# A change to a kernel

A Trainium2 kernel in raw Bass. Each change is traced through the code before it is run; then its result is given, and at the end why.

## The inputs

From the reference program:

~~~python
kernel_name = 'mk_prb_d1_jaxref_r2_9d93a5'
~~~

The reference program's inputs, by name, type and shape:

~~~text
L0_attn_x: float32 [2, 4096, 512]
L0_attn_A_ssm: float32 [512, 16]
L0_attn_B_ssm: float32 [512, 16]
L0_attn_C_ssm: float32 [512, 16]
L0_attn_D_ssm: float32 [512]
L0_attn_scale1: float32 [512]
L0_attn_scale2: float32 [512]
L0_attn_w1: float32 [512, 2048]
L0_attn_b1: float32 [2048]
L0_attn_w2: float32 [2048, 512]
L0_attn_b2: float32 [512]
L0_ffn_w_gate: float32 [1408, 512]
L0_ffn_w_up: float32 [1408, 512]
L0_ffn_w_down: float32 [512, 1408]
~~~

## The kernel

This version passes the check below. Parts that the changes do not touch are left out, as marked.

~~~python
from contextlib import ExitStack
import concourse.bass as bass
from concourse import mybir
ALU = mybir.AluOpType
ACT = mybir.ActivationFunctionType
F32 = mybir.dt.float32
F32R = mybir.dt.float32r
I32 = mybir.dt.int32
AX = mybir.AxisListType.X
P = 128
TOK = 8192
NT = TOK // P
D = 512
KD = D // P
FI = 1408
# ... lines 16 to 18 left out
NF = FI // P
LAG = 3
NP = NT // 2
NW = NP // 2 * NF + LAG
NV = 32
NB = NT // 4
SW = 1
K0 = 11
UW0 = 66
S0 = 99
# ... lines 29 to 36 left out
def first(n):
    return NF * (n // 2) + LAG * (n % 2)
def last(n):
# ... lines 40 to 52 stand in the diff
    JOBS.append(("h", _s - 1))
    if _s in SIDE:
        JOBS.append(SIDE[_s])
JOF = {job: m for m, job in enumerate(JOBS)}
# ... lines 57 to 71 stand in the diff
        return (4, 6)[m % 2]
    return 4 if m < MSSM and JOBS[m][0] == "h" else None
BEFORE = [max((q for q in range(m) if magnitude_bank(q) == magnitude_bank(m)), default=None) for m in range(len(JOBS))]
PLAN = [("bn", t) for t in range(NT)] + [("uw", t) for t in range(NT)]
LOADAT = {p: n for n, p in enumerate(PLAN)}
LATER = PLAN[4:]
ROOTS = [(0, 4), (4, 8), (8, 12), (12, 16)] + [(t, t + 8) for t in range(16, NT, 8)]
def rooted(t):
    return [lo <= t < hi for lo, hi in ROOTS].index(True) + 1
def plan_slice(s):
    def upto(s):
        if s < UW0:
# ... lines 84 to 90 stand in the diff
    b, f = n // 16, n % 16
    if b:
        return [(4 * (b + 1) + (f - 2) // 3, (f - 2) % 3)] if 2 <= f < 14 else []
    steps = [(4 + (f - 5) // 3, 2)] if f in (5, 8, 11, 14) else []
    if 2 <= f < 14 and (f - 2) % 3 < 2:
        steps.append((4 + (f - 2) // 3, (f - 2) % 3))
    return steps
def job_width(m):
    kind, i = JOBS[m]
    if kind == "h":
        return 2 * P * len(pairs(i))
    return CW[(i - 22) // 4] if kind == "w" and i >= 22 else 512
def build(nc, x, A, B, C, Dv, sc1, sc2, w1, b1, w2, b2, wg, wu, wd, cst, out):
    xt = x.rearrange("b (c t) d -> (b c) t d", t=P)
    ot = out.rearrange("b (c t) d -> (b c) t d", t=P)
    r_U = nc.dram_tensor("r_U", [32, P, NT, 16], F32, kind="Internal").ap()
    r_Y = nc.dram_tensor("r_Y", [16, P, P * 16], F32, kind="Internal").ap()
    r_Z = nc.dram_tensor("r_Z", [NT, P, D], F32, kind="Internal").ap()
# ... lines 109 to 114 stand in the diff
            return c.enter_context(nc.sbuf_tensor(name, shape, dt))
        def sem(name):
            return ctx.enter_context(nc.semaphore(name))
        def sems(name, n):
            return [sem(f"{name}{i}") for i in range(n)]
        bank = [ctx.enter_context(nc.psum_tensor(f"bank{i}", [P, 512], F32)) for i in range(8)]
        GB, UB_, DNB, SSB = bank[0], bank[1], [bank[i] for i in (2, 3, 5, 6)], [bank[4], bank[7]]
        VB = bank[7]
# ... lines 123 to 128 left out
        a128 = sbt(ctx, "a128", [P, 2 * NV])
        actx = ExitStack()
        Wd = [sbt(actx, f"Wd{h}", [P, 11, D], F32R) for h in range(2)]
        Wg, Wu = [], []
# ... lines 133 to 139 stand in the diff
        qs = sbt(actx, "qs", [P, 4, 2, 32])
        HT = [sbt(actx, f"HT{h}", [P, 2, 512], F32R) for h in range(2)]
        sg = sbt(actx, "sg", [P, 512])
        st6 = sbt(actx, "st6", [P, 2, 6])
        pctx = ExitStack()
        px = sbt(pctx, "px", [P, 4, D])
        kctx = ExitStack()
# ... lines 147 to 158 left out
        sctx = ExitStack()
# ... lines 160 to 179 left out
        xl1 = sbt(mctx, "xl1", [P, D])
        yl1 = sbt(mctx, "yl1", [P, D])
        for f in (8, 9, 10, 0, 1, 2, 3, 4, 5, 6, 7):
            piece(f)
        G2 = [sbt(mctx, f"G2{h}", [P, 2, D], F32R) for h in range(2)]
        gf = sbt(mctx, "gf", [P, 2, D])
        hT1 = [sbt(mctx, f"hT1{h}", [P, KD, D], F32R) for h in range(2)]
        zx1 = sbt(mctx, "zx1", [P, 4, D])
        sbt(mctx, "pad", [P, (base_ssm - nc.sbuf_base) // 4])
        hT0 = [sbt(mctx, f"hT0{h}", [P, KD, D], F32R) for h in range(2)]
        zx0 = sbt(mctx, "zx0", [P, 4, D])
        xl0 = sbt(mctx, "xl0", [P, D])
        yl0 = sbt(mctx, "yl0", [P, D])
        zl = sbt(mctx, "zl", [P, D])
        b2r = sbt(mctx, "b2r", [P, D])
        vec = sbt(mctx, "vec", [P, 20])
        rs2 = sbt(mctx, "rs2", [P, 2, 4])
        hT = [[hT0[h], hT1[h]] for h in range(2)]
        zx, xl, yl = [zx0, zx1], [xl0, xl1], [yl0, yl1]
        PB, ACC = [bank[7], bank[4]], bank[0:4]
# ... lines 200 to 205 stand in the diff
            sem("g"), sem("gu"), sem("sg"), sem("hm"), sem("t2"), sem("hh"), sem("hl"))
        s_dn, s_z = sem("dn"), sem("z")
        s_bn, s_ba, s_rs, s_rb, s_nb, s_uw = sem("bn"), sem("ba"), sem("rs"), sem("rb"), sem("nb"), sem("uw")
        s_kd, s_ka, s_kE, s_kC, s_kK = sem("kd"), sem("ka"), sem("kE"), sem("kC"), sem("kK")
        s_kR, s_kT, s_kV = sem("kR"), sem("kT"), sem("kV")
        s_uc, s_e, s_scan, s_sb, s_y, s_yo, s_sz = (
            sem("uc"), sem("e"), sem("scan"), sem("sb"), sem("y"), sem("yo"), sem("sz"))
        s_whi, s_wlo, s_xn, s_x1, s_sq, s_r2, s_hs0 = (
            sem("whi"), sem("wlo"), sem("xn"), sem("x1"), sem("sq"), sem("r2"), sem("hs0"))
        s_hs, s_hhi, s_hlo, s_zx0, s_zx1 = sem("hs"), sem("hhi"), sem("hlo"), sem("zx0"), sem("zx1")
        s_w1, s_gl, s_ghi, s_glo, s_w2, s_acc, s_o = (
            sem("w1"), sem("gl"), sem("ghi"), sem("glo"), sem("w2"), sem("acc"), sem("o"))
        d_cs, d_kin, d_xin, d_px = sem("d_cs"), sems("d_kin", 6), sems("d_xin", 4), sems("d_px", 4)
        d_rs, d_a128, d_rW, d_rK = sem("d_rs"), sem("d_a128"), sems("d_rW", 2), sem("d_rK")
        d_rV, d_uo = sem("d_rV"), sems("d_uo", 2)
# ... lines 221 to 226 stand in the diff
        def before(t):
            return t - 1 if 1 <= t <= 4 else t - 2 if t >= 6 else None
# ... lines 229 to 233 left out
        def w_src(i):
            if i < 22:
                return (wg, wu)[i % 2][i // 2 * P:(i // 2 + 1) * P, :]
            c, r = (i - 22) // 4, (i - 22) % 4
            return wd[r * P:(r + 1) * P, CO[c]:CO[c] + CW[c]]
        def job_dst(m):
            kind, i = JOBS[m]
# ... lines 241 to 246 stand in the diff
        def magnitudes(m):
# ... lines 248 to 268 stand in the diff
                kind, i = JOBS[m - 2]
                if kind == "h":
# ... lines 271 to 279 left out
        def sync_program(e):
            def load_w(m):
                if m >= NJ or HEAD[m][0] == "h":
                    return
                kind, i = HEAD[m]
                n = job_width(m)
                if m >= 4:
                    e.wait_ge(s_pa, m - 3)
                e.dma_start(xin[:, m % 4, 0:n], w_src(i) if kind == "w" else xt[i]).then_inc(d_xin[NLOAD[m] % 4], 16)
            def px_load(n):
                if n >= len(PLAN):
                    return
                if n >= 4:
                    kind, t = PLAN[n - 4]
                    e.wait_ge(s_bn if kind == "bn" else s_uw, t + 1)
                e.dma_start(px[:, n % 4], xt[PLAN[n][1]]).then_inc(d_px[n % 4], 16)
            def kernel_w_out(i):
                g, n = i // 4, 4 * (i % 4)
                e.wait_ge(s_kE, 4 * i + 4)
                e.dma_start(r_W[g * P:(g + 1) * P, n * P:(n + 4) * P].rearrange("p (n k) -> p n k", k=P),
                            kE[:, 4 * (i % 2):4 * (i % 2) + 4, 0:P]).then_inc(d_rW[i % 2], 16)
            def kernel_v_out(g):
                e.wait_ge(s_kV, 4 * g + 4)
                e.dma_start(r_V[:, g * P * NST:(g + 1) * P * NST], kV[:].rearrange("p d n -> p (d n)")
                            ).then_inc(d_rV, 16)
            def kernel_row(g):
                e.wait_ge(s_kR, g + 1)
                e.dma_start(r_K[g * P:(g + 1) * P], kR[:]).then_inc(d_rK, 16)
# ... lines 308 to 328 left out
            def v_load(v):
                for h in range(2):
# ... lines 331 to 335 left out
                    for i in range(2):
                        e.dma_start(sV[:, h, :, i], bass.AP(r_V.tensor, NST * (first_channel(v, h) + 16 * i),
                                                            [[D * NST, P], [NST, 4], [1, NST]])).then_inc(d_sV[h], 16)
            def tw_load(v):
# ... lines 340 to 343 left out
                for h in range(2):
                    for i in range(2):
                        e.dma_start(sT[:, h, i], bass.AP(r_K.tensor, 256 * (first_channel(v, h) + 16 * i),
                                                         [[1, P], [256, 4], [1, P]])).then_inc(d_sT[h], 16)
                    for q in range(4):
                        e.dma_start(sW[32 * q:32 * q + 32, h, q % 2],
                                    bass.AP(r_W.tensor, NST * P * (first_channel(v, h) + q),
# ... lines 351 to 359 stand in the diff
                else:
                    e.wait_ge(s_pa, NJ)
                e.dma_start(xin[:, 2 + t % 2], xt[t]).then_inc(d_xr[t % 2], 16)
            def z_out(t):
                e.wait_ge(s_z, t + 1)
                e.dma_start(r_Z[t], xin[:, 2 + t % 2]).then_inc(d_zo[t % 2], 16)
            def ssm_done():
                e.wait_ge(s_y, NV)
                e.wait_ge(s_yo, 2 * NV)
                e.wait_ge(d_sYo, 16 * 16)
                e.wait_ge(s_sb, 2 * NV)
                e.wait_ge(s_uc, 32)
                e.wait_ge(s_scan, 2 * NV)
            def vectors():
                ssm_done()
                e.dma_start(b2r[:], bass.AP(b2.tensor, 0, [[0, P], [1, D]])).then_inc(d_cv[0], 16)
# ... lines 376 to 379 left out
            def w_load(f):
                if f < 11:
                    e.wait_ge(s_gu, NW - 10 + f)
# ... lines 383 to 387 left out
            def pre_load(t):
# ... lines 389 to 395 left out
                e.dma_start(xl[k][:], xt[t]).then_inc(d_xl[t % 2], 16)
                if p is not None:
                    e.wait_ge(s_sq, p + 1)
                for i in range(2):
                    e.dma_start(yl[k][:].rearrange("p (g i k) -> p g i k", i=2, k=16)[:, :, i],
                                bass.AP(r_Y.tensor, (64 * i + t) * P * 16, [[16, P], [P * P * 16, 16], [1, 16]])
# ... lines 402 to 407 left out
            def prepare(t, part):
# ... lines 409 to 412 left out
                if part == 2:
                    if t < 4:
                        pre_load(t + 1)
                    elif t < NT - 2:
# ... lines 417 to 422 stand in the diff
                        z_out(2 * n + 1)
                    if s == (last(n - 1) + 4 if n else NF):
                        residual_load(2 * n)
                        residual_load(2 * n + 1)
                for n in plan_slice(s):
# ... lines 428 to 444 stand in the diff
                    tw_load(0)
                    u_load(1)
                if 0 <= k < 2 * NV:
                    v = k // 2
                    if k % 2 == 0 and v + 2 < NV:
                        u_load(v + 2)
                    if k % 2:
                        if v + 1 < NV:
                            v_load(v + 1)
                            tw_load(v + 1)
# ... lines 455 to 462 stand in the diff
            load_w(1)
            px_load(2)
# ... lines 465 to 467 left out
            for m in range(NJ):
                load_w(m + 3)
                if m == 20:
                    for n in range(4, 7):
                        px_load(n)
                    for n, par in enumerate((A, B, C)):
                        e.dma_start(kA[:, n], par.rearrange("(g p) n -> p g n", p=P)).then_inc(d_kin[n], 16)
                    e.dma_start(kv[:, 0], col(Dv), allow_slow_non_contiguous=True).then_inc(d_kin[3], 16)
# ... lines 476 to 481 stand in the diff
                    vectors()
                    pre_load(0)
# ... lines 484 to 493 left out
            for n in range(2, 16 * NB + 2):
# ... lines 495 to 506 left out
        def tensor_program(e):
            def turn(m):
                nk = job_width(m) // P
                for k in range(nk):
                    if k == 0:
                        e.wait_ge(s_ph, m + 1)
                        if TPOS[m] == 1:
                            e.wait_ge(d_cs, 16)
                        elif m < NJ and TPOS[m] >= 3:
# ... lines 516 to 528 stand in the diff
                        ins.then_inc(s_tr, 1)
            def minus_high(m):
                nk = job_width(m) // P
                e.wait_ge(s_hi, TPOS[m])
                if TPOS[m] == 1:
                    e.wait_ge(s_ni, 1)
                e.matmul(turned(m).rearrange("p (k c) -> p k c", c=P), nI[:], job_dst(m)[0], start=False, stop=True,
                         skip_group_check=True
                         ).then_inc(s_ng, 1)
            def gu_half(w, bi, part=range(KD)):
                f, n = w % NF, 2 * P * len(pairs(w))
                W, bk = ((Wg[f], GB), (Wu[f], UB_))[bi]
                for k in part:
# ... lines 542 to 550 stand in the diff
                                       start=(k == 0 and p_ == 0), stop=(k == KD - 1 and p_ == 2))
                        if k == KD - 1 and p_ == 2:
                            ins.then_inc((s_g, s_gu)[bi], 1)
            def down(w, part=None):
                f = w % NF
                tiles = [2 * n + j for n in pairs(w) for j in range(2)]
                for a, t in enumerate(tiles):
                    if part is not None and a != part:
                        continue
                    n = t // 2
                    for p_, (hh, wh) in enumerate(PASSES):
                        if a == 0 and p_ == 0:
                            e.wait_ge(s_hl, w + 1)
                            e.wait_ge(s_lo, max(TPOS[JOF["w", 22 + 4 * (f // 4) + r]] for r in range(4)))
                        if w == first(n) and n >= 2 and p_ == 0:
                            e.wait_ge(s_z, 2 * (n - 2) + t % 2 + 1)
                        if w == LAG and t % 4 == 2 and p_ == 0:
                            e.wait_ge(s_lo, NTH)
                            e.wait_ge(s_q, NJ)
                        ins = e.matmul(DNB[t % 4][:], HT[hh][:, w % 2, a * P:(a + 1) * P], Wd[wh][:, f, :],
                                       start=(w == first(n) and p_ == 0), stop=(w == last(n) and p_ == 2))
                        if a == len(tiles) - 1 and p_ == 2:
                            ins.then_inc(s_dn, 1)
            def kernel_turn(j):
                e.wait_ge(s_kC, j + 1)
                if j % 4 == 0 and j:
                    e.wait_ge(s_kV, j // 4)
                elif j == 0:
                    e.wait_ge(s_lo, NTH)
                e.matmul(VB[:, j % 4 * P:(j % 4 + 1) * P], kC[:, j % 4], ident, is_transpose=True, start=True, stop=True
                         ).then_inc(s_kT, 1)
            def ssm_states(v):
                e.wait_ge(s_uc, v + 1)
                if v:
# ... lines 585 to 591 stand in the diff
                    for q in range(4):
                        ins = e.matmul(SSB[0][32 * q:32 * q + 32, P * h:P * h + P],
                                       sV[:, h, q].rearrange("p i n -> p (i n)"), sUc[:, v % 2, :, 4 * h + q, :],
                                       start=True, stop=True, skip_group_check=True)
                    ins.then_inc(s_e, 1)
            def ssm_outputs(v):
                if v:
                    e.wait_ge(s_yo, 2 * v)
# ... lines 600 to 620 left out
                ins.then_inc(s_y, 1)
            def window(s):
                k = s - S0
# ... lines 624 to 630 stand in the diff
                if s >= NW:
                    mlp1(s - NW)
                if 2 <= s <= NW:
                    down(s - 2)
                if 0 <= k < 2 * NV and k % 2 == 0:
                    ssm_states(k // 2)
                j = tap_pair(s - 1)
                if j is not None:
                    kernel_turn(j)
                    kernel_turn(j + 1)
            def h_turn(t):
                X = xl[slot(t)]
                T = bank[7] if t < 4 else [bank[5], bank[6]][t % 2]
                e.wait_ge(s_hs0, t + 1)
                if t == 0:
                    e.wait_ge(s_yo, 2 * NV)
                elif t < 4:
                    e.wait_ge(s_hlo, t)
                elif t < 6:
# ... lines 650 to 656 left out
            def mlp1(n):
# ... lines 658 to 665 left out
                if n == 1:
                    e.wait_ge(s_yo, 2 * NV)
# ... lines 668 to 709 left out
        def vector_program(e):
# ... lines 711 to 737 left out
            def h_mult(w):
                n = job_width(JOF["h", w])
                e.wait_ge(s_sg, w + 1)
                e.wait_ge(s_gu, w + 1)
                e.tensor_tensor(sg[:, 0:n], UB_[:, 0:n], sg[:, 0:n], ALU.mult).then_inc(s_hm, 1)
            def h_rows(w):
                m = JOF["h", w]
                n = job_width(m)
                wait_qa(e, m)
                e.wait_ge(s_hm, w + 1)
                e.transpose(qa[:, m % 4, 0:n], sg[:, 0:n]).then_inc(s_src, 1)
            def h_back(w):
                m = JOF["h", w]
                n = job_width(m)
                e.wait_ge(s_ph, m + 1)
                e.transpose(qb[:, m % 2, 0:n], qa[:, m % 4, 0:n]).then_inc(s_t2, 1)
            def x_norm(m, slot_, wait):
                i = JOBS[m][1]
                wait()
                e.wait_ge(s_rb, rooted(i))
                wait_qa(e, m)
                e.tensor_scalar(qa[:, m % 4], xin[:, slot_], mv[:, i, 0:1], rst[:, i // 8, 0, i % 8:i % 8 + 1],
                                ALU.subtract, ALU.mult).then_inc(s_src, 1)
            def biggest(m):
                n = job_width(m)
                s_ = qs[:, m % 4, 0, 0:n // 16]
# ... lines 764 to 771 stand in the diff
                    e.wait_ge(s_ph, m - 3)
                e.tensor_reduce(s_, blk(job_in(m)), AX, ALU.max, apply_absolute_value=True).then_inc(s_mx, 1)
            def inverse(m):
                nb = job_width(m) // 16
                e.wait_ge(s_sc, m + 1)
                e.reciprocal(qs[:, m % 4, 1, 0:nb], qs[:, m % 4, 0, 0:nb]).then_inc(s_rc, 1)
            def front(m):
                s_ = qs[:, m % 4, 0, 0:job_width(m) // 16]
# ... lines 780 to 783 left out
            def mid_a(m):
                Aa, Bb = qa[:, m % 4, 0:job_width(m)], magnitudes(m)
                e.wait_ge(s_ab, m + 1)
                e.scalar_tensor_tensor(Aa, Bb, FLOOR, Aa, ALU.max, ALU.add).then_inc(s_t, 1)
            def mid_b(m):
                n = job_width(m)
                Aa, Bb = qa[:, m % 4, 0:n], magnitudes(m)
                e.wait_ge(s_t, m + 1)
                if magnitude_bank(m) is not None:
                    wait_qb(e, m)
                e.scalar_tensor_tensor(qb[:, m % 2, 0:n], Bb, FLOOR, Aa, ALU.max, ALU.subtract).then_inc(s_q, 1)
            def low(m):
                nk = job_width(m) // P
                hi, lo = job_dst(m)
# ... lines 798 to 803 stand in the diff
                if t >= 2:
                    e.wait_ge(s_ba, t - 1)
# ... lines 806 to 808 left out
            def batch_rsqrt(r):
                lo, hi = ROOTS[r]
                b, w = lo // 8, hi - lo
                v = rtmp[:, 0].rearrange("p (a c) -> p a c", a=2)[:, :, 0:w]
                t = rtmp[:, 1].rearrange("p (a c) -> p a c", a=2)[:, :, 0:w]
                var = mv[:, lo:hi, 1]
                def var_eps():
                    e.wait_ge(s_ba, hi)
# ... lines 817 to 872 left out
            def z_add(t):
                e.wait_ge(s_dn, last(t // 2) + 1)
                e.wait_ge(d_xr[t % 2], 16 * (t // 2 + 1))
                e.tensor_tensor(xin[:, 2 + t % 2], DNB[t % 4][:], xin[:, 2 + t % 2], ALU.add).then_inc(s_z, 1)
            todo = []
            def window(s):
                k = s - S0
                h, x_ = h_job(s), side(s)
# ... lines 881 to 888 stand in the diff
                    ssm_scan(k // 2, 0)
                for n in range(NP):
                    if s == last(n) + 3:
                        z_add(2 * n)
                        z_add(2 * n + 1)
                for n in plan_slice(s):
                    kind, t = LATER[n]
                    if kind == "bn":
# ... lines 897 to 905 stand in the diff
                    prepare((s - PRE0) // 3 - 1, 2)
                if outputs:
                    ssm_scan(k // 2, 1)
                if fronted is not None:
                    mid_a(fronted)
                    mid_b(fronted)
                mid_a(h)
                mid_b(h)
# ... lines 914 to 922 stand in the diff
                for r in range(2):
                    n = 2 * f + r
                    hi, lo = Wp[f][0][:, r], Wp[f][1][:, r]
                    e.wait_ge(s_whi, n + 1)
                    e.tensor_tensor(lo, Wr[f][:, r], hi.bitcast(F32), ALU.subtract).then_inc(s_wlo, 1)
            def tile_add(t):
                X, Y = xl[slot(t)][:], yl[slot(t)][:]
                e.wait_ge(d_xl[t % 2], 16 * (t // 2 + 1))
                e.tensor_scalar(X, X, mv[:, t, 0:1], rst[:, t // 8, 0, t % 8:t % 8 + 1], ALU.subtract, ALU.mult
# ... lines 932 to 935 left out
            def tile_root(t):
# ... lines 937 to 939 left out
                e.tensor_scalar(vv, ss, 1.0 / D, 1e-6, ALU.mult, ALU.add).then_inc(s_r2, 1)
                n_rs[1] += 1
                for step in rsqrt(1, s_r2, vv, yy, tt):
# ... lines 943 to 977 left out
            for m in range(NJ + 2):
                if m < NJ:
                    if HEAD[m][0] == "x":
                        x_norm(m, m % 4, lambda: e.wait_ge(d_xin[NLOAD[m] % 4], 16 * (NLOAD[m] // 4 + 1)))
# ... lines 982 to 1004 left out
            for n in range(2, 16 * NB + 2):
# ... lines 1006 to 1011 left out
                if n < 16 * NB:
# ... lines 1013 to 1017 left out
        def scalar_program(e):
            def magnitude(m):
                n = job_width(m)
                e.wait_ge(s_pa, m + 1)
                if magnitude_bank(m) is None:
                    wait_qb(e, m)
                elif BEFORE[m] is not None:
# ... lines 1025 to 1038 stand in the diff
                    e.wait_ge(s_rc, m + 1)
                    e.activation(r_, r_, ACT.Copy, scale=SHRINK).then_inc(s_rw, 1)
            def low(m):
                e.wait_ge(s_ng, TPOS[m])
                e.activation(job_dst(m)[1], turned(m).rearrange("p (k c) -> p k c", c=P), ACT.Copy).then_inc(s_lo, 1)
            def h_high(w):
                m = JOF["h", w]
                n = job_width(m)
                e.wait_ge(s_t2, w + 1)
                if w >= 2:
                    e.wait_ge(s_dn, w - 1)
                e.activation(HT[0][:, w % 2, 0:n], qb[:, m % 2, 0:n], ACT.Copy).then_inc(s_hh, 1)
            def silu(w):
                n = 2 * P * len(pairs(w))
                e.wait_ge(s_g, w + 1)
                if w >= 1:
                    e.wait_ge(s_src, NSOURCE[JOF["h", w - 1]])
                e.activation(sg[:, 0:n], GB[:, 0:n], ACT.Silu).then_inc(s_sg, 1)
# ... lines 1057 to 1083 left out
            def kernel_v(i):
# ... lines 1085 to 1088 left out
                e.activation(kV[:].rearrange("p d n -> p n d")[:, n:n + 4], VB[:].rearrange("p (n d) -> p n d", d=P),
                             ACT.Copy).then_inc(s_kV, 1)
# ... lines 1091 to 1108 left out
            def ssm_inputs(v):
# ... lines 1110 to 1112 left out
                e.activation(sUc[:, v % 2].rearrange("p i c k -> p k (i c)"), sU[:], ACT.Copy).then_inc(s_uc, 1)
            def ssm_result(v):
# ... lines 1115 to 1117 left out
                to = sY[:].rearrange("p t (j h r b) -> p j r h b t", j=2, h=2, r=2, b=2)
                for r in range(2):
                    e.activation(to[:, v % 2, r], SSB[r][:].rearrange("p (h b t) -> p h b t", h=2, b=2)[:, :, :, ::-1],
# ... lines 1121 to 1130 stand in the diff
                    silu(s)
                if s in (K0 - 3, K0 - 2):
                    kernel_heads(s - K0 + 3)
                if s - 2 in TAPS[1::2]:
                    kernel_v(TAPS.index(s - 2) // 2)
                j = tap_pair(s)
                if j is not None:
# ... lines 1138 to 1144 left out
                if 0 <= k < 2 * NV - 2 and k % 2 == 0:
                    ssm_inputs(k // 2 + 1)
                if side(s) is not None:
                    magnitude(side(s))
                if 0 <= k < 2 * NV and k % 2:
                    ssm_result(k // 2)
            def w_high(f):
                for r in range(2):
                    if r == 0:
                        e.wait_ge(d_wl[f], 32)
                    e.activation(Wp[f][0][:, r], Wr[f][:, r], ACT.Copy).then_inc(s_whi, 1)
# ... lines 1156 to 1193 left out
            e.activation(nI[:], ident, ACT.Copy, scale=-1.0).then_inc(s_ni, 1)
# ... lines 1195 to 1221 left out
        def gpsimd_program(e):
# ... lines 1223 to 1226 left out
            def scaled(m):
                kind, i = JOBS[m]
                n = job_width(m)
                e.wait_ge(s_rc, m + 1)
                if kind == "w" and m >= NJ:
                    r_ = qs[:, m % 4, 1, 0:n // 16]
                    e.tensor_scalar(r_, r_, SHRINK, None, ALU.mult).then_inc(s_rw, 1)
                if kind == "w":
                    e.wait_ge(s_rw, NWEIGHT[m])
                    wait_qa(e, m)
                e.tensor_tensor(blk(qa[:, m % 4, 0:n]), blk(job_in(m)), bc(qs[:, m % 4, 1, 0:n // 16], n // 16),
                                ALU.mult).then_inc(s_pa, 1)
            def dequant(m):
                n = job_width(m)
                e.wait_ge(s_q, m + 1)
                e.tensor_tensor(blk(qa[:, m % 4, 0:n]), blk(qb[:, m % 2, 0:n]), bc(qs[:, m % 4, 0, 0:n // 16], n // 16),
                                ALU.mult).then_inc(s_ph, 1)
            def h_low(w):
                m = JOF["h", w]
                n = job_width(m)
# ... lines 1247 to 1252 stand in the diff
                e.wait_ge(s_kC, j + 1)
                if n == 0:
# ... lines 1255 to 1275 left out
            def window(s):
                k = s - S0
                h, x_, fronted = h_job(s), side(s), side(s - 1)
# ... lines 1279 to 1281 left out
                if 0 <= k < 2 * NV and k % 2:
                    ssm_mask(k // 2, 0)
                    ssm_mask(k // 2, 1)
# ... lines 1285 to 1290 stand in the diff
                    kernel_sum(j + 1)
                if k == -2:
# ... lines 1293 to 1296 left out
                if x_ is not None:
                    scaled(x_)
            def tile_z(t):
# ... lines 1300 to 1306 left out
                elif t == 4:
# ... lines 1308 to 1336 left out
        def _(e):
            sync_program(e)
        @block.tensor
        def _(e):
            tensor_program(e)
        @block.vector
        def _(e):
            vector_program(e)
        @block.scalar
        def _(e):
            scalar_program(e)
        @block.gpsimd
        def _(e):
# ... lines 1350 to 1364 left out
def kernel(**inputs):
# ... lines 1366 to 1371 left out
    for name in _INS + ["constants"]:
        a = _np.ascontiguousarray(constants() if name == "constants" else inputs[name])
        arrays[f"in_{name}_dram"] = a
        args.append(nc.dram_tensor(f"in_{name}_dram", a.shape, _mybir.dt.from_np(a.dtype), kind="ExternalInput").ap())
    shape = tuple(inputs["L0_attn_x"].shape)
    args.append(nc.dram_tensor("out_0_dram", shape, F32, kind="ExternalOutput").ap())
# ... lines 1378 to 1380 left out
~~~

## The check

Each version is built for the chip and then run in the instruction-level simulator with its race detector on. The run must end, and the outputs must be finite and agree with the reference within bounds. A version can fail by a data race, a semaphore race, a deadlock, NaN or inf, wrong values, a read of memory that it has not written, or a refusal by the build. The simulator fills memory that was never written with NaN and refuses most reads of bytes that still belong to an earlier tile.

## Change 1, to the kernel above

~~~diff
--- before.py
+++ after.py
@@ -40,13 +40,15 @@
     return first(n) + NF - 1
 def pairs(w):
     return sorted((n for n in range(NP) if first(n) <= w <= last(n)), key=lambda n: n % 3)
-HEAD = ([("w", i) for i in range(14)] + [("x", 0), ("x", 1)] + [("w", i) for i in range(14, 28)]
+HEAD = ([("w", i) for i in range(14)] + [("x", 0), ("x", 1)] + [("w", i) for i in range(14, 29)]
         + [("x", 2), ("x", 3)])
 NJ = len(HEAD)
-SIDE = {w - 27: ("w", w) for w in range(28, 34)}
-SIDE.update({7: ("x", 4), 8: ("x", 5), NF - 1: ("x", 6), NF: ("x", 7)})
-SIDE.update({NF * i + o: ("x", 4 * i + j) for i in range(2, NB) for o, j in ((-7, 0), (-4, 1), (-2, 2), (-1, 3))})
+SIDE = {1: ("w", 29), 2: ("w", 30), 3: ("w", 31), 4: ("w", 32), 5: ("x", 4), 6: ("w", 33), 7: ("x", 5), 8: ("x", 6),
+        10: ("x", 7)}
+SIDE.update({NF * i + o: ("x", 4 * i + j) for i in range(2, NB) for o, j in ((-9, 0), (-7, 1), (-3, 2), (-2, 3))})
 SIDES = [SIDE[s] for s in sorted(SIDE)]
+PLACE = [q % 2 if q < 6 else (q + 1) % 2 for q in range(len(SIDES))]
+EARLIER = [max((p for p in range(q) if PLACE[p] == PLACE[q]), default=None) for q in range(len(SIDES))]
 SWIN = {job: s for s, job in SIDE.items()}
 JOBS = list(HEAD)
 for _s in range(SW, NW + 1):
@@ -57,15 +59,15 @@
 NWEIGHT = [sum(k == "w" for k, _ in JOBS[:m + 1]) for m in range(len(JOBS))]
 NSOURCE = [m + 1 - NWEIGHT[m] for m in range(len(JOBS))]
 NLOAD = [sum(k != "h" for k, _ in HEAD[:m]) for m in range(NJ)]
-TURNS = [m for m, (k, _) in enumerate(JOBS) if k != "h"]
+TURNS = [m for m, (k, _) in enumerate(JOBS) if k == "w" or m < NJ and k == "x"]
+XTURNS = [m for m, (k, _) in enumerate(JOBS) if k == "x" and m >= NJ]
+XPOS = {m: n + 1 for n, m in enumerate(XTURNS)}
 TPOS = {m: n + 1 for n, m in enumerate(TURNS)}
 NTH = sum(m < NJ for m in TURNS)
 def side(s):
     return JOF[SIDE[s]] if s in SIDE else None
 def h_job(s):
     return JOF["h", s - 1] if SW <= s <= NW else None
-def in_gate(s):
-    return s < UW0 - 1 or S0 - 1 <= s <= S0 + 2 * NV
 MSSM = JOF["h", S0 - 4]
 def magnitude_bank(m):
     if m < NJ:
@@ -84,7 +86,7 @@
             return 0 if s < SW else min(s, 4) if s < 8 else min(s - 3, NT - 4)
         return NT - 4 + min(NT, 2 * (s - UW0 + 1))
     return range(upto(s - 1) if s else 0, max(upto(s), upto(s - 1) if s else 0))
-TAPS = [s for s in range(K0, S0) if s - 2 not in SIDE][0:32]
+TAPS = [s for s in range(K0, S0) if s - 3 not in SIDE][0:32]
 def tap_pair(s):
     return 2 * TAPS.index(s) if s in TAPS else None
 def mlp_steps(n):
@@ -109,6 +111,7 @@
     r_K = nc.dram_tensor("r_K", [D, 256], F32, kind="Internal").ap()
     r_W = nc.dram_tensor("r_W", [D, NST * P], F32, kind="Internal").ap()
     r_V = nc.dram_tensor("r_V", [P, D * NST], F32, kind="Internal").ap()
+    r_X = nc.dram_tensor("r_X", [2, P, D], F32, kind="Internal").ap()
     r_s = nc.dram_tensor("r_s", [D * NST], F32, kind="Internal").ap()
     with ExitStack() as ctx:
         def sbt(c, name, shape, dt=F32):
@@ -133,7 +136,10 @@
         for f in range(NF):
             Wg.append([sbt(actx, f"Wg{f}{h}", [P, KD, P], F32R) for h in range(2)])
             Wu.append([sbt(actx, f"Wu{f}{h}", [P, KD, P], F32R) for h in range(2)])
-        XT = [sbt(actx, f"XT{h}", [P, 3, KD, 2 * P], F32R) for h in range(2)]
+        XT = [sbt(actx, "XT0", [P, 3, KD, 2 * P], F32R)]
+        with ExitStack() as wctx:
+            XW = sbt(wctx, "XW", [P, 3, KD, 2 * P])
+        XT.append(sbt(actx, "XT1", [P, 3, KD, 2 * P], F32R))
         xin = sbt(actx, "xin", [P, 4, 512])
         qa = sbt(actx, "qa", [P, 4, 512])
         qb = sbt(actx, "qb", [P, 2, 512])
@@ -200,6 +206,7 @@
         mctx.close()
         s_mx, s_sc, s_rc, s_rw, s_pa, s_ab = sem("mx"), sem("sc"), sem("rc"), sem("rw"), sem("pa"), sem("ab")
         s_ni = sem("ni")
+        s_xt, s_xh, s_xlo = sem("xt"), sem("xh"), sem("xlo")
         s_t, s_q, s_ph, s_src, s_tr, s_hi, s_ng, s_lo = (
             sem("t"), sem("q"), sem("ph"), sem("src"), sem("tr"), sem("hi"), sem("ng"), sem("lo"))
         s_g, s_gu, s_sg, s_hm, s_t2, s_hh, s_hl = (
@@ -221,6 +228,7 @@
         d_sU, d_sV, d_sW, d_sT, d_sYo = sem("d_sU"), sems("d_sV", 2), sems("d_sW", 2), sems("d_sT", 2), sem("d_sYo")
         d_xs, d_xr, d_zo, d_cv, d_wl = (
             sems("d_xs", 2), sems("d_xr", 2), sems("d_zo", 2), sems("d_cv", 3), sems("d_wl", 16))
+        d_so, d_xb = sems("d_so", 2), sems("d_xb", 2)
         d_xl, d_yl, d_zl, d_oo = sems("d_xl", 2), sems("d_yl", 2), sem("d_zl"), sems("d_oo", 8)
         def slot(t):
             return 0 if t < 4 else t % 2
@@ -241,6 +249,9 @@
             if kind == "w":
                 return w_dst(i)
             return [h[:, i // 2 % 3, :, i % 2 * P:(i % 2 + 1) * P] for h in XT]
+        def whole(m):
+            i = JOBS[m][1]
+            return XW[:, i // 2 % 3, :, i % 2 * P:(i % 2 + 1) * P]
         def inputs(h, w, k):
             u = [n % 3 for n in pairs(w)]
             return XT[h][:, u[0], k, :] if len(u) == 1 else XT[h][:, u[0]:u[1] + 1:u[1] - u[0], k, :]
@@ -248,21 +259,27 @@
             b = magnitude_bank(m)
             return (qb[:, m % 2] if b is None else bank[b])[:, 0:job_width(m)]
         def turned(m):
-            if m < NJ:
-                b = bank[(5, 7)[TPOS[m] % 2]]
-            else:
-                s = SWIN[JOBS[m]] + 2
-                b = GB if in_gate(s) else bank[7] if s < S0 else bank[4]
-            return b[:, 0:job_width(m)]
+            return (bank[(5, 7)[TPOS[m] % 2]] if m < NJ else GB)[:, 0:job_width(m)]
+        def place(m):
+            return PLACE[SIDES.index(JOBS[m])]
+        def loads(m):
+            return PLACE[:SIDES.index(JOBS[m]) + 1].count(place(m))
+        def returns(m):
+            return sum(place(p) == place(m) for p in XTURNS[:XPOS[m]])
         def job_in(m):
             n = job_width(m)
             if JOBS[m][0] != "w":
                 return qa[:, m % 4, 0:n]
-            return xin[:, m % 4 if m < NJ else SIDES.index(JOBS[m]) % 2, 0:n]
+            return xin[:, m % 4 if m < NJ else place(m), 0:n]
         def wait_qa(e, m):
             if m >= 4:
                 kind, i = JOBS[m - 4]
-                e.wait_ge(s_t2 if kind == "h" else s_tr, i + 1 if kind == "h" else TPOS[m - 4])
+                if kind == "h":
+                    e.wait_ge(s_t2, i + 1)
+                elif m - 4 in TPOS:
+                    e.wait_ge(s_tr, TPOS[m - 4])
+                else:
+                    e.wait_ge(d_so[XPOS[m - 4] % 2], 16 * ((XPOS[m - 4] + 1) // 2))
         def wait_qb(e, m):
             if m >= 2:
                 e.wait_ge(s_ph, m - 1)
@@ -351,9 +368,27 @@
                                             [[16 * NST * P, 2], [P, NST], [1, P]])).then_inc(d_sW[h], 16)
             def side_load(q):
                 kind, i = SIDES[q]
-                e.wait_ge(s_pa, NJ if q < 2 else JOF[SIDES[q - 2]] + 1)
-                e.dma_start(xin[:, q % 2, 0:job_width(JOF[SIDES[q]])], w_src(i) if kind == "w" else xt[i]
-                            ).then_inc(d_xs[q % 2], 16)
+                p = EARLIER[q]
+                if p is None:
+                    e.wait_ge(s_pa, NJ)
+                elif SIDES[p][0] == "w":
+                    e.wait_ge(s_pa, JOF[SIDES[p]] + 1)
+                else:
+                    e.wait_ge(s_xt, XPOS[JOF[SIDES[p]]])
+                e.dma_start(xin[:, PLACE[q], 0:job_width(JOF[SIDES[q]])], w_src(i) if kind == "w" else xt[i]
+                            ).then_inc(d_xs[PLACE[q]], 16)
+            def tile_out(m):
+                n = XPOS[m]
+                e.wait_ge(s_ph, m + 1)
+                e.dma_start(r_X[n % 2], qa[:, m % 4]).then_inc(d_so[n % 2], 16)
+            def tile_back(m):
+                n = XPOS[m]
+                e.wait_ge(d_so[n % 2], 16 * ((n + 1) // 2))
+                e.wait_ge(s_pa, m + 1)
+                for q in range(4):
+                    e.dma_start(xin[32 * q:32 * q + 32, place(m)].rearrange("p (k r i) -> p k r i", k=KD, r=4),
+                                bass.AP(r_X.tensor, n % 2 * P * D + 32 * q, [[D, 32], [P, KD], [32 * D, 4], [1, 32]])
+                                ).then_inc(d_xb[place(m)], 16)
             def residual_load(t):
                 if t >= 2:
                     e.wait_ge(d_zo[t % 2], 16 * (t // 2))
@@ -417,6 +452,15 @@
                         pre_load(t + 2)
             def window(s):
                 k = s - S0
+                if side(s - 2) in XPOS:
+                    tile_back(side(s - 2))
+                for i in range(16):
+                    if s == TAPS[2 * i + 1] + 2:
+                        kernel_w_out(i)
+                    if i % 4 == 3 and s == TAPS[2 * i + 1] + 2:
+                        kernel_row(i // 4)
+                    if i % 4 == 3 and s == TAPS[2 * i + 1] + 3:
+                        kernel_v_out(i // 4)
                 for n in range(NP):
                     if s == last(n) + 3:
                         z_out(2 * n)
@@ -428,17 +472,13 @@
                     px_load(LOADAT[LATER[n]] + 3)
                     if LATER[n][0] == "uw":
                         u_out(LATER[n][1])
+                if side(s - 1) in XPOS:
+                    tile_out(side(s - 1))
                 if -40 <= k < -8:
                     decay_load(k + 40)
                 if s == K0:
                     e.wait_ge(s_ka, 3)
                     e.dma_start(r_s.rearrange("(g p n) -> p g n", p=P, n=NST), ks[:, A8]).then_inc(d_rs, 16)
-                for i in range(16):
-                    if s == TAPS[2 * i + 1] + 2:
-                        kernel_w_out(i)
-                    if i % 4 == 3 and s == TAPS[2 * i + 1] + 3:
-                        kernel_row(i // 4)
-                        kernel_v_out(i // 4)
                 if s == S0 - 2:
                     u_load(0)
                     v_load(0)
@@ -455,8 +495,9 @@
                         if v % 2:
                             e.wait_ge(s_yo, 2 * v + 2)
                             e.dma_start(r_Y[v // 2], sY[:].rearrange("p t k -> p (t k)")).then_inc(d_sYo, 16)
-                if s in SIDE and SIDES.index(SIDE[s]) + 1 < len(SIDES):
-                    side_load(SIDES.index(SIDE[s]) + 1)
+                for q, p in enumerate(EARLIER):
+                    if p is not None and s == SWIN[SIDES[p]] + (3 if SIDES[p][0] == "x" else 0):
+                        side_load(q)
             load_w(0)
             px_load(0)
             px_load(1)
@@ -476,6 +517,7 @@
                     e.dma_start(kv[:, 1], col(sc1), allow_slow_non_contiguous=True).then_inc(d_kin[4], 16)
                     e.dma_start(kI[:], cst[:, C_IOTA:C_N]).then_inc(d_kin[5], 16)
             side_load(0)
+            side_load(1)
             for s in range(SW, NW + 1):
                 window(s)
                 if s == PRE0 - 1:
@@ -516,13 +558,7 @@
                             e.wait_ge(s_lo, TPOS[m] - 2)
                         if m >= NJ:
                             e.wait_ge(s_lo, TPOS[m] - 1)
-                            s = SWIN[JOBS[m]] + 2
-                            if in_gate(s):
-                                e.wait_ge(s_sg, s + 1)
-                            elif s > S0:
-                                e.wait_ge(s_yo, 2 * NV)
-                            else:
-                                e.wait_ge(s_kV, 16)
+                            e.wait_ge(s_sg, SWIN[JOBS[m]] + 3)
                     ins = e.matmul(turned(m)[:, k * P:(k + 1) * P], qa[:, m % 4, k * P:(k + 1) * P], ident,
                                    is_transpose=True, start=(k == 0 or m >= NJ), stop=(m >= NJ or k == nk - 1))
                     if k == nk - 1:
@@ -542,9 +578,11 @@
                     for p_, (xh, wh) in enumerate(PASSES):
                         if k == 0 and p_ == 0:
                             needs = [JOF["w", 2 * f + bi]] + [JOF["x", 2 * p + j] for p in pairs(w) for j in range(2)]
-                            if in_gate(w - 1) and w - 3 in SIDE:
+                            if side(w - 3) in TPOS:
                                 needs.append(side(w - 3))
-                            e.wait_ge(s_lo, max(TPOS[m] for m in needs))
+                            e.wait_ge(s_lo, max(TPOS[m] for m in needs if m in TPOS))
+                            if max(needs) in XPOS:
+                                e.wait_ge(s_xlo, max(XPOS[m] for m in needs if m in XPOS))
                             if w >= 1:
                                 e.wait_ge((s_sg, s_hm)[bi], w)
                         ins = e.matmul(bk[:, 0:n], W[wh][:, k, :], inputs(xh, w, k),
@@ -585,7 +623,6 @@
                     e.wait_ge(s_yo, 2 * v)
                 else:
                     e.wait_ge(s_q, MSSM)
-                    e.wait_ge(s_lo, max(TPOS[side(w)] for w in SIDE if w + 2 < S0 - 1))
                     e.wait_ge(s_kV, 16)
                 for h in range(2):
                     e.wait_ge(d_sV[h], 32 * (v + 1))
@@ -624,7 +661,7 @@
                 if s < NW:
                     gu_half(s, 0)
                     gu_half(s, 1)
-                if side(s - 2) is not None:
+                if side(s - 2) in TPOS:
                     turn(side(s - 2))
                 if 0 <= k < 2 * NV and k % 2:
                     ssm_outputs(k // 2)
@@ -764,8 +801,7 @@
                 if JOBS[m][0] == "w" and m < NJ:
                     e.wait_ge(d_xin[NLOAD[m] % 4], 16 * (NLOAD[m] // 4 + 1))
                 elif JOBS[m][0] == "w":
-                    q = SIDES.index(JOBS[m])
-                    e.wait_ge(d_xs[q % 2], 16 * (q // 2 + 1))
+                    e.wait_ge(d_xs[place(m)], 16 * loads(m))
                 else:
                     e.wait_ge(s_src, NSOURCE[m])
                 if m >= 4:
@@ -798,6 +834,12 @@
                 tin = turned(m).rearrange("p (k c) -> p k c", c=P)
                 e.wait_ge(s_hi, TPOS[m])
                 e.tensor_tensor(lo, tin, hi.bitcast(F32), ALU.subtract).then_inc(s_lo, 1)
+            def x_turn(m):
+                n = JOBS[m][1] // 2
+                e.wait_ge(d_xb[place(m)], 64 * returns(m))
+                if n >= 3:
+                    e.wait_ge(s_gu, last(n - 3) + 1)
+                e.transpose(whole(m), xin[:, place(m)].rearrange("p (k c) -> p k c", c=P)).then_inc(s_xt, 1)
             def stats(t):
                 n = LOADAT["bn", t]
                 e.wait_ge(d_px[n % 4], 16 * (n // 4 + 1))
@@ -881,8 +923,10 @@
                 fronted, low_x = side(s - 1), side(s - 3)
                 outputs = 0 <= k < 2 * NV and k % 2
                 h_mult(s - 1)
-                if low_x is not None:
+                if low_x in TPOS:
                     low(low_x)
+                elif low_x is not None:
+                    x_turn(low_x)
                 h_rows(s - 1)
                 front(h)
                 if outputs:
@@ -897,9 +941,9 @@
                         stats(t)
                     if kind == "bn" and t + 1 == ROOTS[rooted(t) - 1][1]:
                         todo.extend(batch_rsqrt(rooted(t) - 1))
-                for step in todo[0:3]:
+                for step in todo[0:6 if s < 14 else 3]:
                     step()
-                del todo[0:3]
+                del todo[0:6 if s < 14 else 3]
                 if PRE0 <= s < PRE0 + 12 and (s - PRE0) % 3 == 1:
                     prepare((s - PRE0) // 3, 1)
                 if PRE0 + 3 <= s < PRE0 + 15 and (s - PRE0) % 3 == 0:
@@ -914,9 +958,8 @@
                 if s in (K0 - 2, K0 - 1):
                     kernel_heads(s - K0 + 2)
                 if x_ is not None:
-                    q = SIDES.index(SIDE[s])
                     if SIDE[s][0] == "x":
-                        x_norm(x_, q % 2, lambda: e.wait_ge(d_xs[q % 2], 16 * (q // 2 + 1)))
+                        x_norm(x_, place(x_), lambda: e.wait_ge(d_xs[place(x_)], 16 * loads(x_)))
                     front(x_)
                 h_back(s - 1)
             def w_low(f):
@@ -1025,14 +1068,13 @@
                     e.wait_ge(s_q, BEFORE[m] + 1)
                 e.activation(magnitudes(m), qa[:, m % 4, 0:n], ACT.Abs, scale=BIG).then_inc(s_ab, 1)
             def high(m):
-                kind, i = JOBS[m]
-                nk = job_width(m) // P
                 hi, _ = job_dst(m)
                 tin = turned(m).rearrange("p (k c) -> p k c", c=P)
                 e.wait_ge(s_tr, TPOS[m])
-                if kind == "x" and i >= 6:
-                    e.wait_ge(s_gu, last(i // 2 - 3) + 1)
                 e.activation(hi, tin, ACT.Copy).then_inc(s_hi, 1)
+            def x_high(m):
+                e.wait_ge(s_xt, XPOS[m])
+                e.activation(job_dst(m)[0], whole(m), ACT.Copy).then_inc(s_xh, 1)
             def weight_inverse(m):
                 if HEAD[m][0] == "w":
                     r_ = qs[:, m % 4, 1, 0:job_width(m) // 16]
@@ -1121,10 +1163,12 @@
                                  ACT.Copy).then_inc(s_yo, 1)
             def window(s):
                 k = s - S0
-                if side(s - 3) is not None:
+                if side(s - 3) in TPOS:
                     high(side(s - 3))
                 if s - 2 >= SW - 1:
                     h_high(s - 2)
+                if side(s - 3) in XPOS:
+                    x_high(side(s - 3))
                 if h_job(s) is not None:
                     magnitude(h_job(s))
                 if s < NW:
@@ -1247,6 +1291,10 @@
                 hi, lo = [h[:, w % 2, 0:n] for h in HT]
                 e.wait_ge(s_hh, w + 1)
                 e.tensor_tensor(lo, qb[:, m % 2, 0:n], hi.bitcast(F32), ALU.subtract).then_inc(s_hl, 1)
+            def x_low(m):
+                hi, lo = job_dst(m)
+                e.wait_ge(s_xh, XPOS[m])
+                e.tensor_tensor(lo, whole(m), hi.bitcast(F32), ALU.subtract).then_inc(s_xlo, 1)
             def kernel_sum(j):
                 g, n = j // NST, j % NST
                 row, tap = kR[:, 0:P], kC[:, j % 4]
@@ -1285,6 +1333,8 @@
                 if fronted is not None:
                     dequant(fronted)
                 dequant(h)
+                if side(s - 3) in XPOS:
+                    x_low(side(s - 3))
                 j = tap_pair(s - 1)
                 if j is not None:
                     kernel_sum(j)
~~~

### Trace

1. The hunks in order.
- HEAD gains weight 28, so NJ goes from 32 to 33. SIDE windows move. PLACE and EARLIER are new.
- TURNS drops the x jobs after the head. XTURNS and XPOS are new. `in_gate` goes.
- TAPS skips s-3 instead of s-2. DRAM `r_X` [2,P,D] is new. XW takes the bytes of XT1.
- New semaphores are s_xt, s_xh, s_xlo, d_so[2] and d_xb[2].
- `turned` is GB for every side weight. `job_in` and `wait_qa` change.
- Sync: `side_load`, `tile_out`, `tile_back`, the tap stores moved to the window's front, `side_load(1)`.
- Tensor: turn and gate waits, and one s_lo wait dropped in `ssm_states`.
- Vector: `x_turn`, and six root steps per window before 14. Scalar: `x_high`. GpSimd: `x_low`.

2. Head. There are 14+2+15+2 = 33 jobs, and loads, slots and banks all follow m. The last turn has TPOS 33, on bank 7. `wait_qa` finds head x jobs in TPOS, since TURNS keeps `m < NJ and k == "x"`. Weight 28 goes through the same `job_dst`.

3. Side weights, at windows 1, 2, 3, 4 and 6. Turning w29 happens in tensor window 3, into GB, after `s_sg >= 4`, which silu(3) supplies; gu_half(3) is earlier on that queue. `gu_half(4)` waits for `side(1)` in s_lo before overwriting GB. w33 is turned in window 8 and lowered in vector window 9. `down(8)`, the first with f//4 = 2, runs in window 10 and waits on s_lo. Every weight arrives in time.

4. Places. SIDES runs 1, 2, 3, 4, 5(x4), 6(w33), 7(x5), 8(x6), 10(x7), 13, 15, 19, 20, 24. PLACE is 0,1,0,1,0,1,1,0,1,0,1,0,1,0. Is x6 loaded in time? EARLIER is q4 (x4), so the load is issued in window 8 behind `s_xt >= 1`. x_turn(x4) is in vector window 8, ahead of x6's x_norm at that window's end. x7 repeats this in window 10. x8 (13) loads in window 11, the tile at 15 in window 13, the tile at 24 in window 22. Before x6's load, sync waits in `tile_out(x5)` for dequant in GpSimd window 8, fed by mid_b in vector window 8, also ahead of that x_norm. No cycle appears.

5. The round trip of x4 (XPOS 1). dequant raises s_ph, and `tile_out` in sync window 6 writes r_X[1]. `tile_back` in window 7 waits `d_so[1] >= 16` and `s_pa >= m+1`. The second proves that x_norm finished reading xin[place]. Four DMAs raise d_xb[0] to 64, and x_turn waits `64 * returns`. Completion is at full count, which the Trainium skill's DMA page requires. XPOS 3 waits d_so[1] >= 32, and its tile_out follows tile_back(1) on the queue, so the two counts never mix.

6. Can tile_out(n) overwrite r_X[n%2] while tile_back(n-2) still reads it? tile_out(3) needs s_ph from dequant in window 9, which needs s_q from vector window 9. Vector passed d_xb for XPOS 1 in window 8. For XPOS 4 the windows are 11 against 10, for XPOS 7 they are 20 against 16, for XPOS 9 25 against 22. The chain orders each pair.

7. Contents. Element (32q+p, k, r, i) of xin receives r_X row 32r+p, column 128k+32q+i. The 32x32 block transpose puts it at partition 32q+i, column 32r+p of chunk k. That is column 128k+32q+i of token 32r+p, the layout the tensor turn gave.

8. XW and XT1. The closed wctx releases XW and XT1 of equal size takes its bytes. x_turn writes the whole value there; x_high reads it and writes XT0; x_low reads both and overwrites in place after s_xh. Each GpSimd output element depends only on its own position. Matmuls read XT1 after `s_xlo`, hence after an F32R write.

9. Is an old XT slot still in use? Tile 6 has n = 3 and waits s_gu >= last(0)+1 = 11; tensor reaches that in window 10, x_turn in window 11. Tile 8 waits 14 in window 16, tile 10 waits 22 in window 22. The scalar write inherits this through s_xt. The first reads: gu_half(11) needs XPOS 2 (x_low in window 10), gu_half(14) needs XPOS 4 (window 13), gu_half(22) needs tiles 8 and 9 (windows 16, 18), gu_half(25) tiles 10 and 11 (22, 23). `max(needs) in XPOS` could miss an x below a later weight, but from w = 11 no side weight remains.

10. `wait_qa` for x jobs. x5 is job m(x4)+4: h5, w33, h6, x5. It waits in vector window 7 for d_so of x4, issued in sync window 6. When no neighbour has a side job, the follower is four windows later. qa is not rewritten under tile_out.

11. Root steps. bn7 is in window 4. Formerly x4 at window 7 had four windows of 3 steps, 12 in all. Now x4 at window 5 has two windows of 6, again 12. Tile 8: bn11 at window 11, three windows of 6 make 18 by window 13. The hidden step body was satisfied with 12, so the vector does not wait on its own later work.

12. Taps. kernel_sum runs in TAPS+1, so kernel_row at +2 finds s_kR coming; kernel_v runs in scalar TAPS+2, kernel_v_out at +3. None needs a later sync entry. The dropped s_lo wait in `ssm_states` guarded side turns on bank 7, and those no longer exist.

13. Legality. GpSimd touches only SBUF. The transpose has a [P,4,128] output with stride 256, one SBUF input. tile_back's source has four dims, `[[D, 32], [P, KD], [32 * D, 4], [1, 32]]`. Other printed loads loop over i to stay at three dims, which hints at a builder limit, yet the Trainium skill does not say. Partition stepping is dim 0 only, as the SBUF page demands. Space is unchanged on SBUF.

14. Weighing. No ordering, value or cycle fault was found. The riskiest new access is x_turn into XT1's bytes, closed by `e.wait_ge(s_gu, last(n - 3) + 1)`. The open risk is a build refusal of the four-dim DMA or the strided transpose; no line shows it. The forecast is a pass.

Verdict before the run: it passes the check (chance of passing: 62 in 100).

### Result

The version passed the check. It also gave the right result on a Trainium2 chip.

## Why change 1 passed

A near version deadlocked:

~~~text
DeadlockException: Deadlock detected!
simulate(): machine quiescent with 9 timeline(s) still parked — deadlock:
  Core 0: PL waits for SP, SP waits for PL.
  Core 0: PL is stuck at I-34853 (TensorCopy, kernel.py:1306): d_rK (Sem186) is 0 and must be >= 16. SP I-326 (DMACopy, kernel.py:324) would add 16, but comes 1 instruction after I-324, where SP is stuck; 3 more instructions would add to it.
  Core 0: SP is stuck at I-324 (DMACopy, kernel.py:383): ph (Sem112) is 73 and must be >= 74. PL I-34864 (TensorTensor, kernel.py:1285) would add 1, but comes 6 instructions after I-34853, where PL is stuck; 203 more instructions would add to it.
[cut]
~~~

From that version to this one:

~~~diff
--- before.py
+++ after.py
@@ -455,4 +455,11 @@
                 if side(s - 2) in XPOS:
                     tile_back(side(s - 2))
+                for i in range(16):
+                    if s == TAPS[2 * i + 1] + 2:
+                        kernel_w_out(i)
+                    if i % 4 == 3 and s == TAPS[2 * i + 1] + 2:
+                        kernel_row(i // 4)
+                    if i % 4 == 3 and s == TAPS[2 * i + 1] + 3:
+                        kernel_v_out(i // 4)
                 for n in range(NP):
                     if s == last(n) + 3:
@@ -473,10 +480,4 @@
                     e.wait_ge(s_ka, 3)
                     e.dma_start(r_s.rearrange("(g p n) -> p g n", p=P, n=NST), ks[:, A8]).then_inc(d_rs, 16)
-                for i in range(16):
-                    if s == TAPS[2 * i + 1] + 2:
-                        kernel_w_out(i)
-                    if i % 4 == 3 and s == TAPS[2 * i + 1] + 3:
-                        kernel_row(i // 4)
-                        kernel_v_out(i // 4)
                 if s == S0 - 2:
                     u_load(0)
~~~

The easiest place to break was the loop between Pool and SP through `d_rK` and `s_ph`. `TAPS` now starts 12, 14, 15, 17, 19, 20, 21, 24, 25, so the first row ends at tap 24. The Pool job for tap 25 runs in window 26 and, by the message, needs `d_rK` 16. That wait is in left-out lines; tying it to the `if n == 0:` branch is likely.

In the near version `kernel_row(0)` stood in SP window 27 (24 + 3), behind `tile_out(side(26))`. That waits `s_ph` for job 73: 33 head jobs, 26 h jobs and 15 side jobs put the tile at index 73, hence 74, the message's value. Its `dequant` is in Pool window 27, after the stuck instruction. SP waits for Pool and Pool for SP.

This version issues `kernel_row(i // 4)` at `TAPS[2 * i + 1] + 2`, window 26, ahead of `tile_out`; `s_kR` for it was raised in Pool window 25. Both the earlier window and the front position keep it clear of `tile_out`. The rule comes from code and message: an in-order queue must issue what another engine needs before waiting on that engine's later work. The kernel before the change also had `kernel_row` at + 3, protected because no `tile_out` made SP wait on `s_ph`.

The trace in hindsight. The forecast was right. Step 12 came nearest: it checked that `s_kR` precedes `kernel_row` and that "None needs a later sync entry", but it never followed the reader of `d_rK`, nor asked why the stores moved ahead of `tile_out`, which is the deciding risk. Steps 4, 6 and 9 soundly close the side loads, `r_X` and the `XT` slots. Step 11's "satisfied with 12" rested on left-out lines, and the pass settles it; step 13's builder limit on four dims was a guess, and the pass shows only that this load, written with four dims, and the strided transpose built and ran, not that there is no such limit.

To carry over. When a change adds a wait to an in-order issuing queue, list the stores that the queue issues after that wait and check that the waited-for engine does not need one of them first, window by window.
